# A change to a kernel

A Trainium2 kernel in raw Bass. Each change is traced through the code before it is run; then its result is given, and at the end why.

## The inputs

From the reference program:

~~~python
kernel_name = 'mk_gnn_ffn_d2_gnn_r8_9377a1'
~~~

The reference program's inputs, by name, type and shape:

~~~text
x: float32 [6250, 256]
src: int32 [100000]
dst: int32 [100000]
edge_weight: float32 [100000]
L0_gnn_w_nbr: float32 [256, 256]
L0_gnn_w_own: float32 [256, 256]
L0_gnn_bias: float32 [256]
L0_ffn_Wr: float32 [256, 8]
L0_ffn_br: float32 [8]
L0_ffn_ln_g: float32 [8, 256]
L0_ffn_ln_b: float32 [8, 256]
L0_ffn_W1: float32 [8, 256, 1024]
L0_ffn_b1: float32 [8, 1024]
L0_ffn_W2: float32 [8, 1024, 256]
L0_ffn_b2: float32 [8, 256]
L1_gnn_W: float32 [3, 256, 256]
L1_gnn_b: float32 [3, 256]
L1_gnn_gamma: float32 [3, 256]
L1_gnn_beta: float32 [3, 256]
L1_ffn_W_fx: float32 [256, 512]
L1_ffn_b_fx: float32 [512]
L1_ffn_W_x: float32 [256, 512]
L1_ffn_b_x: float32 [512]
L1_ffn_W_slice: float32 [64, 64]
L1_ffn_b_slice: float32 [64]
L1_ffn_W_q: float32 [64, 64]
L1_ffn_W_k: float32 [64, 64]
L1_ffn_W_v: float32 [64, 64]
L1_ffn_W_out: float32 [512, 256]
L1_ffn_b_out: float32 [256]
L1_ffn_temperature: float32 [1, 8, 1, 1]
~~~

## The kernel

This version passes the check below. Parts that the changes do not touch are left out, as marked.

~~~python
from contextlib import ExitStack
import concourse.bass as bass
from concourse import mybir
P = 128
F32 = mybir.dt.float32
I32 = mybir.dt.int32
U32 = mybir.dt.uint32
ALU = mybir.AluOpType
ACT = mybir.ActivationFunctionType
AX = mybir.AxisListType
EPS = 1e-5
N = 6250
D = 256
KD = D // P
NT = -(-N // P)
LAST = N - (NT - 1) * P
TG = 7
NG = NT // TG
E = 100000
ET = -(-E // P)
EC = -(-ET // P)
STEPS = ET + NT - 1
HALF = STEPS // 2
U = 10
NB = STEPS // U
OH = 5
AW = D + 1
FAR = 1 << 27
NE = 8
HID = 1024
HJ = HID // P
BR = 2 * P
NBLK = (2 * N + NE * (BR - 1)) // BR
NBLK += NBLK % 2
SLOTS = NBLK * BR
LAYERS = 3
HEADS = 8
DH = 64
GS = 64
PAIRS = HEADS // 2
PRM = KD + KD + HJ
def build(nc, ins, out, dram):
    with ExitStack() as top:
        def sb(name, shape, dt=F32, ctx=top):
            return ctx.enter_context(nc.sbuf_tensor(name, shape, dt))
        def pb(name, ctx, shape=(P, 512), dt=F32):
            return ctx.enter_context(nc.psum_tensor(name, list(shape), dt))
        def sem(name):
            return top.enter_context(nc.semaphore(name))
        c = dict(ident=sb("ident", [P, P]), eps=sb("eps", [P, 1]), valid=sb("valid", [P, NT]), X=sb("X", [P, NT, D]))
        with ExitStack() as g:
            c.update(
                lane=sb("lane", [P, P], F32, g), ACC=sb("ACC", [P, NT, AW], F32, g),
                ones_row=sb("ones_row", [P, NT], F32, g),
                step_src=sb("step_src", [P, STEPS], I32, g), step_dst=sb("step_dst", [P, STEPS], F32, g),
                step_w=sb("step_w", [P, STEPS], F32, g), step_off=sb("step_off", [P, STEPS], I32, g),
                dinv=sb("dinv", [P, NT], F32, g),
            )
            prepare(nc, ins, dram, c, sb, pb, sem)
            first_layer(nc, ins, dram, c, sb, pb, sem)
            mixture(nc, ins, dram, c, sb, pb, sem)
            convolutions(nc, ins, dram, c, sb, pb, sem)
        slices(nc, ins, out, c, sb, pb, sem)
def prepare(nc, ins, dram, c, sb, pb, sem):
    full = (EC - 1) * P * P
    rows = (E - full) // P
    rest = E - full - rows * P
    with ExitStack() as ctx:
        src_i = sb("src_i", [P, EC, P], I32, ctx)
        dst_i = sb("dst_i", [P, EC, P], I32, ctx)
        w_f = sb("w_f", [P, EC, P], F32, ctx)
        src_f = sb("src_f", [P, EC, P], F32, ctx)
        dst_f = sb("dst_f", [P, EC, P], F32, ctx)
        tile_f = sb("tile_f", [P, EC, P], F32, ctx)
        ends_i = sb("ends_i", [P, 2, EC], I32, ctx)
        ends_b = sb("ends_b", [P, 2, EC], I32, ctx)
        ends_f = sb("ends_f", [P, 2, EC], F32, ctx)
        start_f = sb("start_f", [P, 2, EC], F32, ctx)
        step_i = sb("step_i", [P, STEPS], F32, ctx)
        sel = sb("sel", [P, EC, STEPS], F32, ctx)
        ge = sb("ge", [P, 2, STEPS], F32, ctx)
        tmp = sb("tmp", [P, STEPS], F32, ctx)
        tmp2 = sb("tmp2", [P, STEPS], F32, ctx)
        ps = [pb(f"pp{k}", ctx) for k in range(8)]
        s_clear = sem("p_clear")
        s_const = sem("p_const")
        s_x = sem("p_x")
        s_edges = sem("p_edges")
        s_ends = sem("p_ends")
        s_cast = sem("p_cast")
        s_start = sem("p_start")
        s_ge = sem("p_ge")
        s_sel = sem("p_sel")
        s_mm = sem("p_mm")
        s_out = sem("p_out")
        def by_tile(a, t):
            return [(t[:, 0:EC - 1, :], a[0:full].rearrange("(c p e) -> p c e", p=P, e=P)),
                    (t[0:rows, EC - 1, :], a[full:full + rows * P].rearrange("(p e) -> p e", e=P)),
                    (t[rows:rows + 1, EC - 1, 0:rest], a[full + rows * P:E].rearrange("(p e) -> p e", p=1))]
        def heads(a, t, shift):
            o = shift * P
            r = rows - shift
            out = [(t[:, shift, 0:EC - 1], a[o:o + full].rearrange("(c p e) -> p c e", p=P, e=P)[:, :, 0]),
                   (t[0:r, shift, EC - 1:EC], a[o + full:o + full + r * P].rearrange("(p e) -> p e", e=P)[:, 0:1]),
                   (t[r:r + 1, shift, EC - 1:EC], a[full + rows * P:full + rows * P + 1].rearrange("(p e) -> p e", p=1))]
            return out
        block = ctx.enter_context(nc.Block())
        @block.sync
        def _(sp):
            sp.wait_ge(s_clear, 5)
            for t, a in (*by_tile(ins["dst"], dst_i), *by_tile(ins["src"], src_i),
                         *by_tile(ins["edge_weight"], w_f)):
                sp.dma_start(t, a).then_inc(s_edges, 16)
            for t, a in (*heads(ins["dst"], ends_i, 0), *heads(ins["dst"], ends_i, 1)):
                sp.dma_start(t, a, allow_slow_non_contiguous=True).then_inc(s_ends, 16)
        @block.scalar
        def _(act):
            act.wait_ge(s_clear, 5)
            x = ins["x"]
            act.dma_start(c["X"][:, 0:NT - 1, :], x[0:(NT - 1) * P, :].rearrange("(t p) d -> p t d", p=P)).then_inc(s_x, 16)
            act.dma_start(c["X"][0:LAST, NT - 1, :], x[(NT - 1) * P:N, :]).then_inc(s_x, 16)
            act.wait_ge(s_x, 32)
        @block.gpsimd
        def _(g):
            nc.gpsimd.iota(step_i[:, :], [[1, STEPS]], base=0, channel_multiplier=0,
                           allow_small_or_imprecise_dtypes=True).then_inc(s_const, 1)
            nc.gpsimd.iota(tile_f[:, :, :], [[P, EC], [0, P]], base=0, channel_multiplier=1,
                           allow_small_or_imprecise_dtypes=True).then_inc(s_const, 1)
            nc.gpsimd.iota(c["lane"][:, :], [[1, P]], base=0, channel_multiplier=0,
                           allow_small_or_imprecise_dtypes=True).then_inc(s_const, 1)
            nc.gpsimd.memset(c["ident"][:, :], 0.0).then_inc(s_const, 1)
            g.wait_ge(s_const, 4)
            nc.gpsimd.affine_select(out=c["ident"][:, :], in_=c["ident"][:, :], compare_op=ALU.not_equal,
                                    fill=1.0, base=0, pattern=[[-1, P]], channel_multiplier=1).then_inc(s_const, 1)
        @block.vector
        def _(v):
            v.memset(dst_i[:, EC - 1, :], -1).then_inc(s_clear, 1)
            v.memset(src_i[:, EC - 1, :], 0).then_inc(s_clear, 1)
            v.memset(w_f[:, EC - 1, :], 0.0).then_inc(s_clear, 1)
            v.memset(ends_i[:, :, :], FAR).then_inc(s_clear, 1)
            v.memset(c["X"][:, NT - 1, :], 0.0).then_inc(s_clear, 1)
            v.memset(c["eps"][:, :], EPS)
            v.memset(c["ones_row"][:, :], 1.0)
            v.wait_ge(s_ends, 16 * 6)
            v.tensor_scalar(ends_b[:, :, :], ends_i[:, :, :], 7, None, ALU.arith_shift_right).then_inc(s_start, 1)
            v.wait_ge(s_start, 1)
            v.tensor_copy(ends_f[:, :, :], ends_b[:, :, :]).then_inc(s_start, 1)
            v.wait_ge(s_start, 2)
            v.wait_ge(s_const, 5)
            for k in range(2):
                v.tensor_tensor(start_f[:, k, :], ends_f[:, k, :], tile_f[:, :, 0], ALU.add).then_inc(s_start, 1)
            v.wait_ge(s_start, 4)
            v.tensor_scalar(start_f[:, 1, :], start_f[:, 1, :], 1.0, None, ALU.add).then_inc(s_start, 1)
            v.wait_ge(s_start, 5)
            for k in range(EC):
                if k >= 2:
                    v.wait_ge(s_sel, k - 1)
                v.tensor_scalar(ge[:, k % 2, :], step_i[:, :], start_f[:, 0, k:k + 1], None, ALU.is_ge).then_inc(s_ge, 1)
                v.wait_ge(s_ge, k + 1)
                v.scalar_tensor_tensor(out=sel[:, k, :], in0=step_i[:, :], scalar=start_f[:, 1, k:k + 1],
                                       in1=ge[:, k % 2, :], op0=ALU.is_lt, op1=ALU.mult).then_inc(s_sel, 1)
            v.wait_ge(s_edges, 16 * 9)
            v.tensor_copy(src_f[:, :, :], src_i[:, :, :]).then_inc(s_cast, 1)
            v.tensor_scalar(dst_f[:, :, :], dst_i[:, :, :], 1.0, None, ALU.add).then_inc(s_cast, 1)
            v.wait_ge(s_mm, 8)
            n = 0
            for h in range(2):
                r = slice(h * HALF, h * HALF + HALF)
                v.tensor_copy(c["step_src"][:, r], ps[0 + h][:, 0:HALF])
                v.tensor_copy(c["step_w"][:, r], ps[4 + h][:, 0:HALF])
                v.tensor_tensor(tmp[:, r], step_i[:, r], ps[6 + h][:, 0:HALF], ALU.subtract).then_inc(s_out, 1)
                n += 1
                v.wait_ge(s_out, n)
                v.tensor_scalar(c["step_off"][:, r], tmp[:, r], float(AW), None, ALU.mult)
                v.tensor_scalar(tmp2[:, r], tmp[:, r], float(-P), -1.0, ALU.mult, ALU.add).then_inc(s_out, 1)
                n += 1
                v.wait_ge(s_out, n)
                v.tensor_tensor(c["step_dst"][:, r], tmp2[:, r], ps[2 + h][:, 0:HALF], ALU.add)
        @block.tensor
        def _(pe):
            pe.wait_ge(s_const, 5)
            pe.wait_ge(s_sel, EC)
            pe.wait_ge(s_edges, 16 * 9)
            pe.wait_ge(s_cast, 2)
            for q, lst in enumerate((src_f, dst_f, w_f, tile_f)):
                for h in range(2):
                    for k in range(EC):
                        mm = pe.matmul(ps[2 * q + h][:, 0:HALF], lst[:, k, :], sel[:, k, h * HALF:(h + 1) * HALF],
                                       start=(k == 0), stop=(k == EC - 1))
                    mm.then_inc(s_mm, 1)
def settle(eng):
    eng.nop(nofuse=True)
def gather_ring(nc, c, table, sb, sem, ctx, tag):
    r = dict(
        rows=sb(f"rows_{tag}", [P, U, AW], F32, ctx), now=sb(f"now_{tag}", [P, U], I32, ctx),
        hot=sb(f"hot_{tag}", [P, OH, P], F32, ctx), table=table,
        s_now=sem(f"{tag}_now"), s_row=[sem(f"{tag}_row{u}") for u in range(U)],
        s_scaled=sem(f"{tag}_scaled"), s_hot=sem(f"{tag}_hot"), s_mm=sem(f"{tag}_mm"), s_add=sem(f"{tag}_add"),
        s_credit=sem(f"{tag}_credit"),
    )
    return r
def steps_pool(nc, c, r, g, it0):
    H = U // 2
    def body(i, it):
        for u in range(U):
            s = it * U + u
            g.wait_ge(r["s_mm"], s + 1)
            if u % H == 0:
                g.wait_ge(r["s_mm"], s + H)
                nc.gpsimd.tensor_copy(r["now"][:, u:u + H], c["step_src"][:, bass.ds(i * U + u, H)]).then_inc(r["s_now"], 1)
                g.wait_ge(r["s_now"], it * 2 + u // H + 1)
            settle(g)
            nc.gpsimd.indirect_dma_start(
                out=r["rows"][:, u, 0:D], out_offset=None, in_=r["table"][:, :],
                in_offset=bass.IndirectOffsetOnAxis(ap=r["now"][:, u:u + 1], axis=0)).then_inc(r["s_row"][u], 16)
    with g.Fori(0, NB) as i:
        body(i, i + it0)
def steps_tensor(nc, c, r, pe, psum, width, it0):
    with pe.Fori(0, NB) as i:
        it = i + it0
        for u in range(U):
            s = it * U + u
            if r["scaled"]:
                pe.wait_ge(r["s_scaled"], s + 1)
            else:
                pe.wait_ge(r["s_row"][u], it * 16 + 16)
            pe.wait_ge(r["s_hot"], s + 1)
            pe.wait_ge(r["s_add"], s + 1)
            pe.matmul(psum[u % OH][:, 0:width], r["hot"][:, u % OH, :], r["rows"][:, u, 0:width],
                      start=True, stop=True).then_inc(r["s_mm"], 1)
def steps_vector(nc, c, r, v, psum, width, it0):
    acc = c["ACC"][:, :, :].rearrange("p t d -> p (t d)")
    def hot(i, u):
        v.tensor_scalar(r["hot"][:, u % OH, :], c["lane"][:, :], c["step_dst"][:, bass.ds(i * U + u, 1)], None,
                        ALU.is_equal).then_inc(r["s_hot"], 1)
    with v.Fori(0, NB) as i:
        it = i + it0
        hot(i, 0)
        hot(i, 1)
        for u in range(U):
            s = it * U + u
            if u + 2 < U:
                hot(i, u + 2)
            off = v.value_load(c["step_off"][0:1, bass.ds(i * U + u, 1)], min_val=0, max_val=AW * (NT - 1))
            a = acc[:, bass.ds(off, width)]
            v.wait_ge(r["s_mm"], s + 1 + U)
            v.wait_ge(r["s_add"], s + OH)
            v.tensor_tensor(a, psum[u % OH][:, 0:width], a, ALU.add).then_inc(r["s_add"], 1)
def steps_scale(nc, c, r, act, it0):
    with act.Fori(0, NB) as i:
        it = i + it0
        for u in range(U):
            act.wait_ge(r["s_row"][u], it * 16 + 16)
            settle(act)
            act.activation(r["rows"][:, u, 0:D], r["rows"][:, u, 0:D], ACT.Copy,
                           scale=c["step_w"][:, bass.ds(i * U + u, 1)]).then_inc(r["s_scaled"], 1)
def credits(nc, r, v):
    v.memset(r["rows"][:, :, D:AW], 1.0).then_inc(r["s_mm"], U)
    v.memset(r["hot"][:, :, :], 0.0).then_inc(r["s_add"], OH)
def first_layer(nc, ins, dram, c, sb, pb, sem):
    with ExitStack() as ctx:
        r = gather_ring(nc, c, dram["table"], sb, sem, ctx, "a")
        r["scaled"] = True
        w = sb("w_both", [P, KD, 2 * D], F32, ctx)
        bias = sb("bias_a", [P, D], F32, ctx)
        xn = sb("xn_a", [P, TG, D], F32, ctx)
        xt = sb("xt_a", [P, TG, D], F32, ctx)
        h = sb("h_a", [P, NT, D], F32, ctx)
        stat = sb("stat_a", [P, TG, 6], F32, ctx)
        mv = sb("mv_a", [P, TG, 2], F32, ctx)
        sd = sb("sd_a", [P, TG], F32, ctx)
        rs = sb("rs_a", [P, TG], F32, ctx)
        s_w = sem("n_w")
        s_stat = sem("n_stat")
        s_mv = sem("n_mv")
        s_sd = sem("n_sd")
        s_rs = sem("n_rs")
        s_xn = sem("n_xn")
        s_T = sem("n_T")
        s_xt = sem("n_xt")
        s_M = sem("n_M")
        s_h = sem("n_h")
        s_own = sem("n_own")
        s_acc = sem("n_acc")
        s_tab = sem("n_tab")
        with ExitStack() as pc, nc.Block() as block:
            pT = [pb(f"pT_a{k}", pc) for k in range(2)]
            pN = [pb(f"pN_a{k}", pc) for k in range(3)]
            pO = [pb(f"pO_a{k}", pc) for k in range(3)]
            @block.sync
            def _(sp):
                sp.dma_start(w[:, :, 0:D], ins["L0_gnn_w_nbr"].rearrange("(k p) d -> p k d", p=P)).then_inc(s_w, 16)
                sp.dma_start(w[:, :, D:2 * D], ins["L0_gnn_w_own"].rearrange("(k p) d -> p k d", p=P)).then_inc(s_w, 16)
                sp.dma_start(bias[:, :], ins["L0_gnn_bias"].rearrange("(o d) -> o d", o=1).to_broadcast([P, D])).then_inc(s_w, 16)
                table = dram["table"].rearrange("(t p) d -> p t d", p=P)
                with sp.Fori(0, NG) as g:
                    sp.wait_ge(s_h, g * TG + TG)
                    sp.dma_start(table[:, bass.ds(g * TG, TG), :], h[:, bass.ds(g * TG, TG), :]).then_inc(s_tab, 16)
                sp.wait_ge(s_tab, 16 * NG)
            @block.vector
            def _(v):
                credits(nc, r, v)
                v.wait_ge(s_w, 48)
                with v.Fori(0, NG) as g:
                    for u in range(TG):
                        v.bn_stats(stat[:, u, :], c["X"][:, g * TG + u, :]).then_inc(s_stat, 1)
                    v.wait_ge(s_stat, g * TG + TG)
                    settle(v)
                    for u in range(TG):
                        v.bn_aggr(mv[:, u, :], stat[:, u, :]).then_inc(s_mv, 1)
                    v.wait_ge(s_sd, g + 1)
                    v.reciprocal(rs[:, :], sd[:, :]).then_inc(s_rs, 1)
                    v.wait_ge(s_rs, g + 1)
                    for u in range(TG):
                        v.wait_ge(s_M, g * TG + 1)
                        v.tensor_scalar(xn[:, u, :], c["X"][:, g * TG + u, :], mv[:, u, 0:1], rs[:, u:u + 1],
                                        ALU.subtract, ALU.mult).then_inc(s_xn, 1)
                    for u in range(TG):
                        t = g * TG + u
                        v.wait_ge(s_M, t + 2)
                        v.tensor_tensor(c["ACC"][:, t, 0:D], pO[u % 3][:, 0:D], c["X"][:, t, :], ALU.add).then_inc(s_own, 1)
                        v.wait_ge(s_own, t + 1)
                        v.tensor_tensor(c["ACC"][:, t, 0:D], c["ACC"][:, t, 0:D], bias[:, :], ALU.add).then_inc(s_acc, 1)
                v.memset(c["ACC"][:, :, D:AW], 1.0)
            @block.scalar
            def _(act):
                with act.Fori(0, NG) as g:
                    act.wait_ge(s_mv, g * TG + TG)
                    act.activation(sd[:, :], mv[:, :, 1], ACT.Sqrt, bias=c["eps"][:, 0:1]).then_inc(s_sd, 1)
                    for u in range(TG + 1):
                        if u < TG:
                            t = g * TG + u
                            act.wait_ge(s_T, t + 1)
                            act.activation(xt[:, u, :], pT[u % 2][:, 0:D], ACT.Copy).then_inc(s_xt, 1)
                        if u > 0:
                            t = g * TG + u - 1
                            act.wait_ge(s_M, t + 2)
                            settle(act)
                            act.activation(h[:, t, :], pN[(u - 1) % 3][:, 0:D], ACT.Copy).then_inc(s_h, 1)
            @block.tensor
            def _(pe):
                pe.wait_ge(s_w, 48)
                pe.matmul(pN[0][:, 0:P], c["ident"][:, :], c["ident"][:, :], start=True, stop=True).then_inc(s_M, 1)
                def turn(g, u):
                    pe.wait_ge(s_xn, g * TG + u + 1)
                    if u >= 2:
                        pe.wait_ge(s_xt, g * TG + u - 1)
                    for k in range(KD):
                        mm = pe.transpose(pT[u % 2][:, k * P:(k + 1) * P], xn[:, u, k * P:(k + 1) * P], c["ident"][:, :])
                    mm.then_inc(s_T, 1)
                with pe.Fori(0, NG) as g:
                    turn(g, 0)
                    for u in range(TG):
                        if u + 1 < TG:
                            turn(g, u + 1)
                        t = g * TG + u
                        pe.wait_ge(s_xt, t + 1)
                        if u >= 3:
                            pe.wait_ge(s_h, t - 2)
                            pe.wait_ge(s_own, t - 2)
                        for n, bank in enumerate((pN[u % 3], pO[u % 3])):
                            for k in range(KD):
                                mm = pe.matmul(bank[:, 0:D], xt[:, u, k * P:(k + 1) * P], w[:, k, n * D:(n + 1) * D],
                                               start=(k == 0), stop=(k == KD - 1))
                        mm.then_inc(s_M, 1)
        with ExitStack() as pc, nc.Block() as block:
            psum = [pb(f"pa{k}", pc) for k in range(OH)]
            @block.gpsimd
            def _(g):
                steps_pool(nc, c, r, g, 0)
            @block.scalar
            def _(act):
                steps_scale(nc, c, r, act, 0)
            @block.tensor
            def _(pe):
                steps_tensor(nc, c, r, pe, psum, AW, 0)
            @block.vector
            def _(v):
                steps_vector(nc, c, r, v, psum, AW, 0)
def wait(eng, s, value):
    if not isinstance(value, int) or value > 0:
        eng.wait_ge(s, value)
def route(nc, ins, dram, c, moe, sb, pb, sem):
    with ExitStack() as ctx:
        u1 = sb("u_r", [P, TG, D], F32, ctx)
        ut = sb("ut_r", [P, TG, D], F32, ctx)
        wr = sb("wr_r", [P, KD, NE], F32, ctx)
        br = sb("br_r", [P, NE], F32, ctx)
        lg = sb("lg_r", [P, TG, NE], F32, ctx)
        zero = sb("zero_r", [P, 2 * D], F32, ctx)
        stat = sb("stat_r", [P, TG, 6], F32, ctx)
        mv = sb("mv_r", [P, TG, 2], F32, ctx)
        sd = sb("sd_r", [P, TG], F32, ctx)
        rs = sb("rs_r", [P, TG], F32, ctx)
        t8 = sb("t8_r", [P, TG, 8], F32, ctx)
        i8 = sb("i8_r", [P, TG, 8], U32, ctx)
        dsd = sb("dsd_r", [P, NT], F32, ctx)
        s_w, s_zero, s_fill = sem("r_w"), sem("r_zero"), sem("r_fill")
        s_deg, s_stat, s_mv, s_sd, s_rs = sem("r_deg"), sem("r_stat"), sem("r_mv"), sem("r_sd"), sem("r_rs")
        s_u, s_x, s_T, s_ut, s_L, s_lg, s_top = (sem("r_u"), sem("r_x"), sem("r_T"), sem("r_ut"), sem("r_L"),
                                                 sem("r_lg"), sem("r_top"))
        pT = [pb(f"pT_r{k}", ctx) for k in range(3)]
        pL = [pb(f"pL_r{k}", ctx) for k in range(3)]
        block = ctx.enter_context(nc.Block())
        @block.sync
        def _(sp):
            sp.dma_start(wr[:, :, :], ins["L0_ffn_Wr"].rearrange("(k p) e -> p k e", p=P)).then_inc(s_w, 16)
            sp.dma_start(br[:, :], ins["L0_ffn_br"].rearrange("(o e) -> o e", o=1).to_broadcast([P, NE])).then_inc(s_w, 16)
            for e in range(NE):
                at = 0
                for name, n in (("L0_ffn_ln_g", KD), ("L0_ffn_ln_b", KD), ("L0_ffn_b1", HJ)):
                    sp.dma_start(moe["prm"][:, e, at:at + n], ins[name][e, :].rearrange("(k p) -> p k", p=P),
                                 allow_slow_non_contiguous=True).then_inc(s_w, 16)
                    at += n
            sp.wait_ge(s_zero, 1)
            sp.dma_start(dram["disp"].rearrange("(b p r) d -> p b (r d)", p=P, r=2),
                         zero[:, :].rearrange("p (o d) -> p o d", o=1).to_broadcast([P, NBLK + 1, 2 * D])).then_inc(s_fill, 16)
            sp.dma_start(dram["y"][SLOTS:SLOTS + BR, :].rearrange("(p r) d -> p (r d)", r=2), zero[:, :]).then_inc(s_fill, 16)
            sp.wait_ge(s_fill, 32)
            sp.wait_ge(s_w, 16 * (2 + 3 * NE))
        @block.vector
        def _(v):
            v.memset(zero[:, :], 0.0).then_inc(s_zero, 1)
            v.wait_ge(s_deg, 1)
            v.reciprocal(c["dinv"][:, :], dsd[:, :])
            v.wait_ge(s_w, 16 * (2 + 3 * NE))
            def normalise(g, src, dst, r, done):
                for u in range(TG):
                    v.bn_stats(stat[:, u, :], src(u)).then_inc(s_stat, 1)
                v.wait_ge(s_stat, r * TG + TG)
                settle(v)
                for u in range(TG):
                    v.bn_aggr(mv[:, u, :], stat[:, u, :]).then_inc(s_mv, 1)
                v.wait_ge(s_sd, r + 1)
                v.reciprocal(rs[:, :], sd[:, :]).then_inc(s_rs, 1)
                v.wait_ge(s_rs, r + 1)
                for u in range(TG):
                    v.tensor_scalar(dst(u), src(u), mv[:, u, 0:1], rs[:, u:u + 1],
                                    ALU.subtract, ALU.mult).then_inc(done, 1)
            with v.Fori(0, NG) as g:
                normalise(g, lambda u: c["ACC"][:, g * TG + u, 0:D], lambda u: u1[:, u, :], g * 2, s_u)
                v.wait_ge(s_u, g * TG + TG)
                normalise(g, lambda u: u1[:, u, :], lambda u: c["X"][:, g * TG + u, :], g * 2 + 1, s_x)
                for u in range(TG):
                    v.wait_ge(s_L, g * TG + u + 1)
                    v.tensor_tensor(lg[:, u, :], pL[u % 3][:, 0:NE], br[:, :], ALU.add).then_inc(s_lg, 1)
                v.wait_ge(s_lg, g * TG + TG)
                settle(v)
                for u in range(TG):
                    v.max(t8[:, u, :], lg[:, u, :]).then_inc(s_top, 1)
                v.wait_ge(s_top, g * (3 * TG) + TG)
                settle(v)
                for u in range(TG):
                    v.max_index(i8[:, u, :], t8[:, u, :], lg[:, u, :]).then_inc(s_top, 2)
                v.wait_ge(s_top, g * (3 * TG) + 3 * TG)
                settle(v)
                v.tensor_copy(moe["top"][:, bass.ds(g * TG, TG), :], t8[:, :, 0:2])
                v.tensor_copy(moe["idx"][:, bass.ds(g * TG, TG), :], i8[:, :, 0:2])
        @block.scalar
        def _(act):
            act.activation(dsd[:, :], c["ACC"][:, :, D], ACT.Sqrt).then_inc(s_deg, 1)
            with act.Fori(0, NG) as g:
                for k in range(2):
                    act.wait_ge(s_mv, (g * 2 + k) * TG + TG)
                    act.activation(sd[:, :], mv[:, :, 1], ACT.Sqrt, bias=c["eps"][:, 0:1]).then_inc(s_sd, 1)
                for u in range(TG):
                    act.wait_ge(s_T, g * TG + u + 1)
                    act.activation(ut[:, u, :], pT[u % 3][:, 0:D], ACT.Copy).then_inc(s_ut, 1)
# ... lines 469 to 471 left out
            def turn(g, u):
                pe.wait_ge(s_u, g * TG + u + 1)
                if u >= 3:
                    pe.wait_ge(s_ut, g * TG + u - 2)
                for k in range(KD):
                    mm = pe.transpose(pT[u % 3][:, k * P:(k + 1) * P], u1[:, u, k * P:(k + 1) * P], c["ident"][:, :])
                mm.then_inc(s_T, 1)
# ... lines 479 to 490 left out
def place(nc, c, moe, sb, pb, sem):
    with ExitStack() as ctx:
        EN = NE * NT
        node = sb("node", [P, NT], F32, ctx)
        blk = sb("blk", [P, NBLK + 1], F32, ctx)
        before = sb("before", [P, P], F32, ctx)
# ... lines 497 to 513 left out
        pW, pC = pb("pW", ctx), pb("pC", ctx)
        s_c, s_v, s_e, s_r, s_mm = sem("l_const"), sem("l_step"), sem("l_exp"), sem("l_gap"), sem("l_mm")
        s_m = sem("l_m")
        block = ctx.enter_context(nc.Block())
        @block.gpsimd
        def _(g):
            nc.gpsimd.iota(node[:, :], [[P, NT]], base=0, channel_multiplier=1,
                           allow_small_or_imprecise_dtypes=True).then_inc(s_c, 1)
            nc.gpsimd.iota(blk[:, :], [[1, NBLK + 1]], base=0, channel_multiplier=0,
                           allow_small_or_imprecise_dtypes=True).then_inc(s_c, 1)
            nc.gpsimd.memset(ones[:, :], 1.0).then_inc(s_c, 1)
            g.wait_ge(s_c, 3)
            nc.gpsimd.affine_select(out=before[:, :], in_=ones[:, :], compare_op=ALU.is_gt, fill=0.0,
                                    base=0, pattern=[[1, P]], channel_multiplier=-1).then_inc(s_c, 1)
        @block.scalar
        def _(act):
            act.wait_ge(s_r, 1)
            act.activation(ratio[:, :], gap[:, :], ACT.Exp).then_inc(s_e, 1)
        @block.tensor
        def _(pe):
            pe.wait_ge(s_c, 4)
            pe.wait_ge(s_m, 1)
            mf = m[:, :, :].rearrange("p e t -> p (e t)")
            pe.matmul(pW[:, 0:EN], before[:, :], mf, start=True, stop=True).then_inc(s_mm, 1)
            pe.matmul(pC[:, 0:EN], ones[:, :], mf, start=True, stop=True).then_inc(s_mm, 1)
        @block.vector
        def _(v):
            n = [0]
            def then(ins):
                ins.then_inc(s_v, 1)
                n[0] += 1
                v.wait_ge(s_v, n[0])
# ... lines 546 to 566 left out
            then(ins)
            v.wait_ge(s_mm, 2)
            then(v.tensor_copy(cnt[:, :, :], pC[:, 0:EN].rearrange("p (e t) -> p e t", e=NE)))
            for e in range(NE):
# ... lines 571 to 597 left out
def dispatch(nc, dram, c, moe, sb, sem):
    with ExitStack() as ctx:
        stage = sb("stage_d", [P, TG, D], F32, ctx)
        now = sb("now_d", [P, 2, TG], I32, ctx)
        s_now, s_stage, s_put = sem("d_now"), sem("d_stage"), sem("d_put")
        block = ctx.enter_context(nc.Block())
        @block.scalar
        def _(act):
            def body(g):
                wait(act, s_put, g * (32 * TG))
                if not isinstance(g, int):
                    settle(act)
                for u in range(TG):
                    act.activation(stage[:, u, :], c["X"][:, g * TG + u, :], ACT.Copy).then_inc(s_stage, 1)
            body(0)
            with act.Fori(1, NG) as g:
                body(g)
        @block.gpsimd
        def _(q):
            def body(g):
                wait(q, s_put, g * (32 * TG))
                if not isinstance(g, int):
                    settle(q)
                for k in range(2):
                    nc.gpsimd.tensor_copy(now[:, k, :], moe["pos"][:, k, bass.ds(g * TG, TG)]).then_inc(s_now, 1)
                q.wait_ge(s_now, g * 2 + 2)
                for u in range(TG):
                    q.wait_ge(s_stage, g * TG + u + 1)
                    settle(q)
                    for k in range(2):
                        nc.gpsimd.indirect_dma_start(
                            out=dram["disp"][:, :], out_offset=bass.IndirectOffsetOnAxis(ap=now[:, k, u:u + 1], axis=0),
                            in_=stage[:, u, :], in_offset=None).then_inc(s_put, 16)
            body(0)
            with q.Fori(1, NG) as g:
                body(g)
            q.wait_ge(s_put, NG * 32 * TG)
def experts(nc, ins, dram, c, moe, sb, pb, sem):
    with ExitStack() as ctx:
# ... lines 637 to 658 left out
        def pairs(eng, body):
            body(0)
            with eng.Fori(1, NBLK // 2) as i:
                body(i)
        @block.sync
        def _(sp):
            def tokens(b, q, use):
                wait(sp, s_T, b - 1)
                sp.dma_start(tok[:, q, :, :], rows[:, b, :, :]).then_inc(s_tok[q], 16)
            tokens(0, 0, 0)
            def body(i):
                for q in range(2):
                    b = i * 2 + q
                    e = sp.value_load(moe["expert"][0:1, bass.ds(b, 1)], min_val=0, max_val=NE - 1)
                    wait(sp, s_mm2, b - 1)
                    sp.dma_start(w1[:, q, :, :], w1_d[:, bass.ds(e, 1), :, :].rearrange("p o k h -> p (o k) h")).then_inc(s_w[q], 16)
                    sp.dma_start(w2[:, q, :, :], w2_d[:, bass.ds(e, 1), :, :].rearrange("p o j d -> p (o j) d")).then_inc(s_w[q], 16)
                    wait(sp, s_y, b * 2 - 2)
                    sp.dma_start(b2[:, q, :], b2_d[bass.ds(e, 1), :].to_broadcast([P, D])).then_inc(s_w[q], 16)
                    tokens(b + 1, 1 - q, None)
            pairs(sp, body)
        @block.vector
        def _(v):
            def inputs(b, q):
                e = v.value_load(moe["expert"][0:1, bass.ds(b, 1)], min_val=0, max_val=NE - 1)
                wait(v, s_h, b * 4 - 4)
                v.tensor_copy(prm[:, q, :], moe["prm"][:, bass.ds(e, 1), :].rearrange("p o n -> p (o n)")).then_inc(s_prm, 1)
                v.wait_ge(s_prm, b + 1)
                v.wait_ge(s_T, b + 1)
                for k in range(KD):
                    ins_ = v.tensor_scalar(xe[:, q, k, :], pT[:, k * BR:(k + 1) * BR], prm[:, q, k:k + 1],
                                           prm[:, q, KD + k:KD + k + 1], ALU.mult, ALU.add)
                ins_.then_inc(s_xe, 1)
            inputs(0, 0)
            def body(i):
                for q in range(2):
                    b = i * 2 + q
                    inputs(b + 1, 1 - q)
                    wait(v, s_st[q], i * 16)
                    if not isinstance(i, int):
                        settle(v)
                    v.wait_ge(s_mm2, b + 1)
                    for m in range(2):
                        v.tensor_tensor(y[:, q, m, :], pY[m][:, 0:D], b2[:, q, :], ALU.add).then_inc(s_y, 1)
            pairs(v, body)
        @block.scalar
        def _(act):
            def body(i):
                for q in range(2):
                    b = i * 2 + q
                    for j in range(HJ // 2):
                        act.wait_ge(s_mm1, b * (HJ // 2) + j + 1)
                        for n in range(2):
                            k = 2 * j + n
                            a = act.activation(h[:, k, :], pH[j][:, n * BR:(n + 1) * BR], ACT.Gelu,
                                               bias=prm[:, q, 2 * KD + k:2 * KD + k + 1])
                        a.then_inc(s_h, 1)
            pairs(act, body)
        @block.tensor
        def _(pe):
            def turn(b, q):
                pe.wait_ge(s_tok[q], 16)
                for m in range(2):
                    for k in range(KD):
                        mm = pe.transpose(pT[:, k * BR + m * P:k * BR + (m + 1) * P], tok[:, q, m, k * P:(k + 1) * P], c["ident"][:, :])
                mm.then_inc(s_T, 1)
            turn(0, 0)
            def body(i):
                for q in range(2):
                    b = i * 2 + q
                    pe.wait_ge(s_xe, b + 1)
                    pe.wait_ge(s_w[q], i * 48 + 48)
                    for j in range(HJ // 2):
                        for n in range(2):
                            o = (2 * j + n) * P
                            for k in range(KD):
                                mm = pe.matmul(pH[j][:, n * BR:(n + 1) * BR], w1[:, q, k, o:o + P], xe[:, q, k, :],
                                               start=(k == 0), stop=(k == KD - 1))
                        mm.then_inc(s_mm1, 1)
                    pe.wait_ge(s_tok[1 - q], i * 16 + 16 * (1 + q))
                    for m in range(2):
                        for k in range(KD):
                            mm = pe.transpose(pT[:, k * BR + m * P:k * BR + (m + 1) * P], tok[:, 1 - q, m, k * P:(k + 1) * P],
                                              c["ident"][:, :])
                    mm.then_inc(s_T, 1)
                    wait(pe, s_y, b * 2)
                    for j in range(HJ):
                        if j % 2 == 0:
                            pe.wait_ge(s_h, b * (HJ // 2) + j // 2 + 1)
                        for m in range(2):
                            mm = pe.matmul(pY[m][:, 0:D], h[:, j, m * P:(m + 1) * P], w2[:, q, j, :],
                                           start=(j == 0), stop=(j == HJ - 1))
                    mm.then_inc(s_mm2, 1)
            pairs(pe, body)
        @block.gpsimd
        def _(g):
            def body(i):
                for q in range(2):
                    b = i * 2 + q
                    g.wait_ge(s_y, b * 2 + 2)
                    settle(g)
                    g.dma_start(yrows[:, b, :, :], y[:, q, :, :]).then_inc(s_st[q], 16)
            pairs(g, body)
            for q in range(2):
                g.wait_ge(s_st[q], 16 * (NBLK // 2))
def combine(nc, dram, c, moe, sb, sem):
    with ExitStack() as ctx:
        got = sb("got_c", [P, 2, TG, D], F32, ctx)
        now = sb("now_c", [P, 2, TG], I32, ctx)
        s_now, s_sum = sem("c_now"), sem("c_sum")
        s_got = [sem(f"c_got{u}") for u in range(TG)]
        block = ctx.enter_context(nc.Block())
        @block.gpsimd
        def _(q):
            def body(g):
                wait(q, s_sum, g * (2 * TG))
                if not isinstance(g, int):
                    settle(q)
                for k in range(2):
                    nc.gpsimd.tensor_copy(now[:, k, :], moe["pos"][:, k, bass.ds(g * TG, TG)]).then_inc(s_now, 1)
                q.wait_ge(s_now, g * 2 + 2)
                settle(q)
                for u in range(TG):
                    for k in range(2):
                        nc.gpsimd.indirect_dma_start(
                            out=got[:, k, u, :], out_offset=None, in_=dram["y"][:, :],
                            in_offset=bass.IndirectOffsetOnAxis(ap=now[:, k, u:u + 1], axis=0)).then_inc(s_got[u], 16)
            body(0)
            with q.Fori(1, NG) as g:
                body(g)
        @block.vector
        def _(v):
            with v.Fori(0, NG) as g:
                for u in range(TG):
                    t = g * TG + u
                    v.wait_ge(s_got[u], g * 32 + 32)
                    v.scalar_tensor_tensor(out=c["X"][:, t, :], in0=got[:, 0, u, :], scalar=moe["wt"][:, 0, bass.ds(t, 1)],
                                           in1=c["ACC"][:, t, 0:D], op0=ALU.mult, op1=ALU.add).then_inc(s_sum, 1)
                    v.wait_ge(s_sum, t * 2 + 1)
                    v.scalar_tensor_tensor(out=c["X"][:, t, :], in0=got[:, 1, u, :], scalar=moe["wt"][:, 1, bass.ds(t, 1)],
                                           in1=c["X"][:, t, :], op0=ALU.mult, op1=ALU.add).then_inc(s_sum, 1)
def mixture(nc, ins, dram, c, sb, pb, sem):
    with ExitStack() as ctx:
        moe = dict(
            wt=sb("moe_w", [P, 2, NT], F32, ctx), pos=sb("moe_pos", [P, 2, NT], I32, ctx),
            expert=sb("moe_expert", [P, NBLK + 1], I32, ctx), top=sb("moe_top", [P, NT, 2], F32, ctx),
            idx=sb("moe_idx", [P, NT, 2], U32, ctx), prm=sb("moe_prm", [P, NE, PRM], F32, ctx),
        )
        route(nc, ins, dram, c, moe, sb, pb, sem)
        place(nc, c, moe, sb, pb, sem)
        dispatch(nc, dram, c, moe, sb, sem)
        experts(nc, ins, dram, c, moe, sb, pb, sem)
        combine(nc, dram, c, moe, sb, sem)
def convolutions(nc, ins, dram, c, sb, pb, sem):
    with ExitStack() as ctx:
# ... lines 814 to 833 left out
        def _(sp):
            sp.dma_start(w[:, :, :, :], ins["L1_gnn_W"].rearrange("l (k p) d -> p l k d", p=P)).then_inc(s_w, 16)
            for k, name in enumerate(("L1_gnn_b", "L1_gnn_gamma", "L1_gnn_beta")):
                sp.dma_start(vec[:, k, :, :], ins[name].rearrange("(o l) d -> o l d", o=1).to_broadcast([P, LAYERS, D])).then_inc(s_w, 16)
            with sp.Fori(0, LAYERS) as l:
                with sp.Fori(0, NG) as g:
                    sp.wait_ge(s_h, l * NT + g * TG + TG)
                    sp.dma_start(table[:, bass.ds(g * TG, TG), :], c["ACC"][:, bass.ds(g * TG, TG), 0:D]).then_inc(s_tab, 16)
            sp.wait_ge(s_tab, 16 * NG * LAYERS)
        @block.gpsimd
        def _(q):
            with q.Fori(0, LAYERS) as l:
                q.wait_ge(s_tab, l * (16 * NG) + 16 * NG)
                settle(q)
                steps_pool(nc, c, r, q, l * NB)
        @block.tensor
        def _(pe):
            pe.wait_ge(s_w, 64)
            pe.matmul(pM[0][:, 0:P], c["ident"][:, :], c["ident"][:, :], start=True, stop=True).then_inc(s_M, 1)
            def nodes(l):
                def turn(g, u):
                    t = g * TG + u
                    pe.wait_ge(s_xin, l * NT + t + 1)
                    if u >= 1:
                        pe.wait_ge(s_xt, l * NT + t)
                    for k in range(KD):
                        mm = pe.transpose(pT[0][:, k * P:(k + 1) * P], xin[:, u, k * P:(k + 1) * P], c["ident"][:, :])
                    mm.then_inc(s_T, 1)
                with pe.Fori(0, NG) as g:
                    turn(g, 0)
                    for u in range(TG):
# ... lines 865 to 870 left out
                        for k in range(KD):
                            mm = pe.matmul(pM[u % 2][:, 0:D], xt[:, u, k * P:(k + 1) * P],
                                           w[:, l, k, :] if isinstance(l, int) else w[:, bass.ds(l, 1), k, :].rearrange("p o d -> p (o d)"),
                                           start=(k == 0), stop=(k == KD - 1))
                        mm.then_inc(s_M, 1)
# ... lines 876 to 881 left out
        def _(act):
            def nodes(l):
                with act.Fori(0, NG) as g:
# ... lines 885 to 890 left out
                    for u in range(TG + 1):
# ... lines 892 to 894 left out
                        if u > 0:
# ... lines 896 to 898 left out
                            act.activation(c["ACC"][:, t, 0:D], pM[(u - 1) % 2][:, 0:D], ACT.Copy,
                                           scale=c["dinv"][:, bass.ds(t, 1)]).then_inc(s_h, 1)
            nodes(0)
            with act.Fori(1, LAYERS) as l:
# ... lines 903 to 907 left out
        def _(v):
            credits(nc, r, v)
            v.wait_ge(s_w, 64)
            def moments(n, src):
                for u in range(TG):
                    v.bn_stats(stat[:, u, :], src(u)).then_inc(s_stat, 1)
                v.wait_ge(s_stat, n * TG + TG)
                settle(v)
                for u in range(TG):
                    v.bn_aggr(mv[:, u, :], stat[:, u, :]).then_inc(s_mv, 1)
                v.wait_ge(s_sd, n + 1)
                v.reciprocal(rs[:, :], sd[:, :]).then_inc(s_rs, 1)
                v.wait_ge(s_rs, n + 1)
            def row(k, l):
                return vec[:, k, bass.ds(l, 1), :].rearrange("p o d -> p (o d)")
            def epilogue(l, g):
                n = l * NG + g
                for u in range(TG):
                    t = g * TG + u
                    v.scalar_tensor_tensor(out=z[:, u, :], in0=c["ACC"][:, t, 0:D], scalar=c["dinv"][:, bass.ds(t, 1)],
                                           in1=row(0, l), op0=ALU.mult, op1=ALU.add).then_inc(s_z, 1)
                v.wait_ge(s_z, n * TG + TG)
# ... lines 930 to 960 left out
def slices(nc, ins, out, c, sb, pb, sem):
    with ExitStack() as ctx:
        wc = sb("wc", [P, KD, HEADS * GS], F32, ctx)
        bc = sb("bc", [P, HEADS * GS], F32, ctx)
        SWT = sb("SWT", [P, NT, HEADS * GS], F32, ctx)
        mo = sb("mo", [P, PAIRS, D], F32, ctx)
        diag = sb("diag", [P, 4, P], F32, ctx)
        sums = sb("sums", [P, PAIRS, AW], F32, ctx)
        fold_weights(nc, ins, c, wc, bc, diag, sb, pb, sem)
        slice_nodes(nc, c, wc, bc, SWT, sums, sb, pb, sem)
        attend(nc, ins, c, diag, sums, mo, sb, pb, sem)
        project(nc, ins, out, c, SWT, mo, sb, pb, sem)
def fold_weights(nc, ins, c, wc, bc, diag, sb, pb, sem):
    with ExitStack() as ctx:
# ... lines 975 to 983 left out
        pB = pb("pB_f", ctx)
        s_zero, s_in, s_xt, s_T, s_mm, s_v = (sem("f_zero"), sem("f_in"), sem("f_xt"), sem("f_T"), sem("f_mm"), sem("f_v"))
        s_mask = sem("f_mask")
        NIN = 2 * 4 + 4
        block = ctx.enter_context(nc.Block())
        @block.sync
        def _(sp):
            sp.wait_ge(s_zero, 1)
            for n, name in enumerate(("L1_ffn_W_slice", "L1_ffn_W_q", "L1_ffn_W_k", "L1_ffn_W_v")):
                for a in range(2):
                    sp.dma_start(diag[a * DH:(a + 1) * DH, n, a * DH:(a + 1) * DH], ins[name]).then_inc(s_in, 16)
            sp.dma_start(wx[:, :, :], ins["L1_ffn_W_x"].rearrange("(k p) n -> p k n", p=P)).then_inc(s_in, 16)
            sp.dma_start(bx[:, :], ins["L1_ffn_b_x"].rearrange("(a p) -> p a", p=P), allow_slow_non_contiguous=True).then_inc(s_in, 16)
            sp.dma_start(bs[:, :], ins["L1_ffn_b_slice"].rearrange("(o g) -> o g", o=1).to_broadcast([P, GS])).then_inc(s_in, 16)
            sp.dma_start(tp[:, :], ins["L1_ffn_temperature"].rearrange("o h a b -> o (h a b)").to_broadcast([P, HEADS])).then_inc(s_in, 16)
        @block.gpsimd
        def _(g):
            nc.gpsimd.affine_select(out=c["X"][:, NT - 1, :], in_=c["X"][:, NT - 1, :], compare_op=ALU.is_ge,
                                    fill=0.0, base=LAST - 1, pattern=[[0, D]], channel_multiplier=-1).then_inc(s_mask, 1)
        @block.vector
        def _(v):
# ... lines 1005 to 1015 left out
            v.wait_ge(s_v, 3)
            v.wait_ge(s_mm, KD + 1)
            for h in range(HEADS):
                cols = slice(h * GS, (h + 1) * GS)
# ... lines 1020 to 1028 left out
        def _(pe):
# ... lines 1030 to 1034 left out
            for k in range(KD):
                pe.wait_ge(s_xt, k + 1)
                for a in range(PAIRS):
                    mm = pe.matmul(pW[k][:, a * P:(a + 1) * P], wxt[:, k, a, :], diag[:, 0, :], start=True, stop=True)
                mm.then_inc(s_mm, 1)
            pe.wait_ge(s_v, 1)
            for a in range(PAIRS):
                mm = pe.matmul(pB[:, a * P:(a + 1) * P], bxb[:, a, :], diag[:, 0, :], start=True, stop=True)
            mm.then_inc(s_mm, 1)
def slice_nodes(nc, c, wc, bc, SWT, sums, sb, pb, sem):
    SW = HEADS * GS
    R = 3
    with ExitStack() as ctx:
# ... lines 1048 to 1066 left out
        block = ctx.enter_context(nc.Block())
        def heads(ap):
            return ap.rearrange("p (h g) -> p h g", h=HEADS)
        @block.vector
        def _(v):
            v.memset(zero[:, :], 0.0).then_inc(s_zero, 1)
            v.memset(z[:, :, :], 0.0).then_inc(s_z, 1)
            def logits(g, u):
                t = g * TG + u
                x = u % R
                v.wait_ge(s_L, t + 1)
                v.tensor_tensor(z[:, x, :], pL[u % 2][:, :], bc[:, :], ALU.add).then_inc(s_z, 1)
                v.wait_ge(s_z, t + 2)
                v.tensor_reduce(red[:, x, 0, :], heads(z[:, x, :]), AX.X, ALU.max).then_inc(s_max, 1)
                v.wait_ge(s_max, t + 1)
                v.tensor_tensor(heads(z[:, x, :]), heads(z[:, x, :]),
                                red[:, x, 0, :].rearrange("p (h o) -> p h o", o=1).to_broadcast([P, HEADS, GS]),
                                ALU.subtract).then_inc(s_sub, 1)
# ... lines 1085 to 1099 left out
            with v.Fori(0, NG) as g:
# ... lines 1101 to 1109 left out
                v.wait_ge(s_S, g * TG + 1)
                v.tensor_copy(un[:, :, D:AW].rearrange("p u o -> p (u o)"), c["valid"][:, bass.ds(g * TG, TG)])
                for u in range(TG):
                    v.tensor_scalar(un[:, u, 0:D], c["X"][:, g * TG + u, :], mv[:, u, 0:1], rs[:, u:u + 1],
# ... lines 1114 to 1183 left out
def attend(nc, ins, c, diag, sums, mo, sb, pb, sem):
    with ExitStack() as ctx:
# ... lines 1186 to 1203 left out
        HALVES = [slice(0, DH), slice(DH, 2 * DH)]
        def flat(x):
            return x[:, :, :].rearrange("p a n -> p (a n)")
        @block.sync
        def _(sp):
            sp.dma_start(wfx[:, :, :], ins["L1_ffn_W_fx"].rearrange("(k p) n -> p k n", p=P)).then_inc(s_in, 16)
            sp.dma_start(bfx[:, :], ins["L1_ffn_b_fx"].rearrange("(o n) -> o n", o=1).to_broadcast([P, HEADS * DH])).then_inc(s_in, 16)
            sp.dma_start(wo[:, :, :], ins["L1_ffn_W_out"].rearrange("(a p) d -> p a d", p=P)).then_inc(s_in, 16)
        @block.tensor
        def _(pe):
            def done(n, fn):
                pe.wait_ge(s_v, n)
                for a in range(PAIRS):
                    mm = fn(a)
                mm.then_inc(s_pe, 1)
# ... lines 1219 to 1224 left out
            def tokens(a):
                for k in range(KD):
                    mm = pe.matmul(bank[2][:, cols[a]], st[:, k, a, :], wfx[:, k, cols[a]], start=(k == 0), stop=(k == KD - 1))
                return mm
            done(1, tokens)
            done(2, lambda a: pe.transpose(bank[3][:, cols[a]], tok[:, a, :], c["ident"][:, :]))
            def qkv(a):
                pe.matmul(bank[4][:, cols[a]], diag[:, 1, :], tokT[:, a, :], start=True, stop=True)
                pe.matmul(bank[5][:, cols[a]], diag[:, 2, :], tokT[:, a, :], start=True, stop=True)
                return pe.matmul(bank[6][:, cols[a]], tokT[:, a, :], diag[:, 3, :], start=True, stop=True)
# ... lines 1235 to 1240 left out
        def _(act):
            act.wait_ge(s_exp, 1)
            act.activation(sc[:, :, :], sc[:, :, :], ACT.Exp).then_inc(s_exp, 1)
# ... lines 1244 to 1247 left out
            def then(i):
                i.then_inc(s_c, 1)
                n[0] += 1
                v.wait_ge(s_c, n[0])
# ... lines 1252 to 1283 left out
            def wide(k):
                return red[:, k, :].rearrange("p (a o) -> p a o", o=1).to_broadcast([P, PAIRS, DH])
# ... lines 1286 to 1300 left out
def project(nc, ins, out, c, SWT, mo, sb, pb, sem):
    with ExitStack() as ctx:
        bo = sb("bo_o", [P, D], F32, ctx)
        wt = sb("wt_o", [P, TG, HEADS * GS], F32, ctx)
        pO = [pb(f"pO_o{k}", ctx) for k in range(TG)]
        s_in, s_wt, s_b, s_mm, s_x, s_out = sem("o_in"), sem("o_wt"), sem("o_b"), sem("o_mm"), sem("o_x"), sem("o_out")
        block = ctx.enter_context(nc.Block())
        @block.sync
        def _(sp):
            sp.dma_start(bo[:, :], ins["L1_ffn_b_out"].rearrange("(o d) -> o d", o=1).to_broadcast([P, D])).then_inc(s_in, 16)
            rows = out[0:(NT - 1) * P, :].rearrange("(t p) d -> p t d", p=P)
            with sp.Fori(0, NG - 1) as g:
                sp.wait_ge(s_x, g * TG + TG)
                sp.dma_start(rows[:, bass.ds(g * TG, TG), :], c["X"][:, bass.ds(g * TG, TG), :]).then_inc(s_out, 16)
            sp.wait_ge(s_x, NT)
            sp.dma_start(rows[:, (NG - 1) * TG:NT - 1, :], c["X"][:, (NG - 1) * TG:NT - 1, :]).then_inc(s_out, 16)
            sp.dma_start(out[(NT - 1) * P:N, :], c["X"][0:LAST, NT - 1, :]).then_inc(s_out, 16)
            sp.wait_ge(s_out, 16 * (NG + 1))
        @block.scalar
        def _(act):
            def body(g):
                for u in range(TG):
                    wait(act, s_mm, (g - 1) * TG + u + 1)
                    if not isinstance(g, int):
                        settle(act)
                    act.activation(wt[:, u, :], SWT[:, g * TG + u, :], ACT.Copy).then_inc(s_wt, 1)
            body(0)
            with act.Fori(1, NG) as g:
                body(g)
        @block.tensor
        def _(pe):
            def body(g):
                for u in range(TG):
                    t = g * TG + u
                    pe.wait_ge(s_wt, t + 1)
                    wait(pe, s_x, t - TG + 1)
                    for a in range(PAIRS):
                        mm = pe.matmul(pO[u][:, 0:D], wt[:, u, a * P:(a + 1) * P], mo[:, a, :], start=(a == 0), stop=(a == PAIRS - 1))
                    mm.then_inc(s_mm, 1)
            body(0)
            with pe.Fori(1, NG) as g:
                body(g)
        @block.vector
        def _(v):
            v.wait_ge(s_in, 16)
            with v.Fori(0, NG) as g:
                for u in range(TG):
                    t = g * TG + u
                    v.tensor_tensor(c["X"][:, t, :], c["X"][:, t, :], bo[:, :], ALU.add).then_inc(s_b, 1)
                for u in range(TG):
                    t = g * TG + u
                    v.wait_ge(s_b, t + 1)
                    v.wait_ge(s_mm, t + 1)
                    v.tensor_tensor(c["X"][:, t, :], pO[u][:, 0:D], c["X"][:, t, :], ALU.add).then_inc(s_x, 1)
_INS = ['x', 'src', 'dst', 'edge_weight', 'L0_gnn_w_nbr', 'L0_gnn_w_own', 'L0_gnn_bias',
# ... lines 1356 to 1359 left out
def kernel(**inputs):
# ... lines 1361 to 1366 left out
    for name in _INS:
        a = _np.ascontiguousarray(inputs[name])
        arrays[f"in_{name}"] = a
        ins[name] = nc.dram_tensor(f"in_{name}", a.shape, _mybir.dt.from_np(a.dtype), kind="ExternalInput").ap()
    out = nc.dram_tensor("out_0", (N, D), _mybir.dt.float32, kind="ExternalOutput").ap()
    dram = {name: nc.dram_tensor(name, (rows, D), _mybir.dt.float32, kind="Internal").ap()
# ... lines 1373 to 1377 left out
~~~

## The check

Each version is built for the chip and then run in the instruction-level simulator with its race detector on. The run must end, and the outputs must be finite and agree with the reference within bounds. A version can fail by a data race, a semaphore race, a deadlock, NaN or inf, wrong values, a read of memory that it has not written, or a refusal by the build. The simulator fills memory that was never written with NaN and refuses most reads of bytes that still belong to an earlier tile.

## Change 1, to the kernel above

~~~diff
--- before.py
+++ after.py
@@ -196,7 +196,7 @@
         hot=sb(f"hot_{tag}", [P, OH, P], F32, ctx), table=table,
         s_now=sem(f"{tag}_now"), s_row=[sem(f"{tag}_row{u}") for u in range(U)],
         s_scaled=sem(f"{tag}_scaled"), s_hot=sem(f"{tag}_hot"), s_mm=sem(f"{tag}_mm"), s_add=sem(f"{tag}_add"),
-        s_credit=sem(f"{tag}_credit"),
+        s_read=sem(f"{tag}_read"),
     )
     return r
 def steps_pool(nc, c, r, g, it0):
@@ -206,13 +206,14 @@
             s = it * U + u
             g.wait_ge(r["s_mm"], s + 1)
             if u % H == 0:
-                g.wait_ge(r["s_mm"], s + H)
+                g.wait_ge(r["s_read"], s + H)
                 nc.gpsimd.tensor_copy(r["now"][:, u:u + H], c["step_src"][:, bass.ds(i * U + u, H)]).then_inc(r["s_now"], 1)
                 g.wait_ge(r["s_now"], it * 2 + u // H + 1)
             settle(g)
             nc.gpsimd.indirect_dma_start(
                 out=r["rows"][:, u, 0:D], out_offset=None, in_=r["table"][:, :],
-                in_offset=bass.IndirectOffsetOnAxis(ap=r["now"][:, u:u + 1], axis=0)).then_inc(r["s_row"][u], 16)
+                in_offset=bass.IndirectOffsetOnAxis(ap=r["now"][:, u:u + 1], axis=0),
+                engine_sem=r["s_read"]).then_inc(r["s_row"][u], 16)
     with g.Fori(0, NB) as i:
         body(i, i + it0)
 def steps_tensor(nc, c, r, pe, psum, width, it0):
@@ -257,6 +258,7 @@
 def credits(nc, r, v):
     v.memset(r["rows"][:, :, D:AW], 1.0).then_inc(r["s_mm"], U)
     v.memset(r["hot"][:, :, :], 0.0).then_inc(r["s_add"], OH)
+    v.memset(r["now"][:, :], 0).then_inc(r["s_read"], U)
 def first_layer(nc, ins, dram, c, sb, pb, sem):
     with ExitStack() as ctx:
         r = gather_ring(nc, c, dram["table"], sb, sem, ctx, "a")
~~~

### Trace

1. The diff in order.
 - `gather_ring`: `s_credit` becomes `s_read`, so the semaphore count is unchanged.
 - `steps_pool`, before the refill of half of `now`: the wait on `s_mm` at `s + H` becomes a wait on `s_read` at the same value.
 - The gather gains `engine_sem=r["s_read"]` beside its `.then_inc(r["s_row"][u], 16)`.
 - `credits`: a Vector memset of `now` (int32 [P, 10]) adds U = 10 to `s_read`.

2. Constants: ET = 782, NT = 49, STEPS = 830, U = 10, H = 5, NB = 83. `s_credit` appears in no printed line besides its definition. Parts of `convolutions` are left out.

3. First trip, it = 0. At u = 0 Pool needs `s_mm` >= 1 and `s_read` >= 5; the credits give 10 on each. At u = 5 it needs `s_read` >= 10, again met by the credit. The first write of `now` on Pool follows a wait that only the memset's increment can meet, so memset and `tensor_copy` are ordered. The memset writes integer 0 into an int32 SBUF tile on Vector, which is legal, and its increment by U has the form of the `s_mm` credit.

4. Does the second trip refill `now[:, 0:5]` too early? At it = 1, u = 0, s = 10, so the wait is `s_read` >= 15: credit 10 plus five gathers. Taking the engine semaphore as one increment per gather once Pool has finished with the offsets, the fifth increment belongs to gather 4, the last reader of columns 0 to 4. At u = 5 the wait is 20, which covers gathers 5 to 9, the readers of columns 5 to 9. The numbers match exactly.

5. Can a different increment meet the wait for 15? Gathers 5 to 9 are already issued by then and add to the same semaphore. All ten are Pool instructions. The Trainium skill's account of SWDGE has Q7 cores build the descriptors, and it calls the GpSimd queue strict FIFO, per Q7 core. That supports increments in gather order, if the increment is posted at the end of generation. The skill does not describe this `engine_sem` operand, so its size and moment remain an assumption. An increment of 16, or one posted at issue, would let the copy overtake gathers 1 to 4, since `s_mm` >= 11 covers only gather 0.

6. Middle and last trips. At it = 40, u = 5: s = 405, wait 410 = 10 + 400, all gathers through trip 39. At it = 82, u = 5: s = 825, wait 830 = 10 + 820, all gathers through trip 81. No wait asks for gathers not yet issued, so Pool cannot lock itself here.

7. The removed wait also held back row buffers. Is `rows[:, u, :]` still safe? `g.wait_ge(r["s_mm"], s + 1)` precedes every gather. At it = 1, u = 3, s = 13 and `s_mm` >= 14 means matmul 3 has finished with that row. `s_row[3]` gets its second 16 only after that matmul, which was itself behind the first 16, directly or through `s_scaled`. Each row semaphore still has one transfer in flight.

8. Does the copy still precede its gathers? `s_now` is waited at `it * 2 + u // H + 1`: 1 and 2 in trip 0, 3 and 4 in trip 1. The five gathers of each half follow this wait and `settle(g)`. The completion wait covers the offset read across Q7 cores.

9. Layers. `convolutions` prints `credits(nc, r, v)` before its loops and `steps_pool(nc, c, r, q, l * NB)`. For l = 1, s starts at 830 and the wait is 835 = 10 + 825, which covers gathers up to 824 of the previous layer, the last users of columns 0 to 4. Its Vector credit is in the same block as Pool, and Pool waits for it. `s_tab` still guards the table ahead of each layer.

10. Legality of the new operand: the gather is issued from Pool with offsets in SBUF int32, as it was. Completion stays at 16 on `s_row[u]`, a DMA multiple. `s_read` is a separate semaphore for the engine side. Nothing printed shows a rule against it.

11. Weighing. The riskiest access is the `tensor_copy` into `now[:, u:u + H]` while gathers 1 to 4 of the half may still be reading offsets. `g.wait_ge(r["s_read"], s + H)` closes it, provided the engine increment is one per gather and follows the offset read. The credit arithmetic fits that meaning on every trip. The forecast is a pass; the leading alternative is a data race on `now`, should the offset read be counted until DMA completion.

Verdict before the run: it passes the check (chance of passing: 68 in 100).

### Result

The version failed with a data race.

~~~text
RaceCondition: Single-core race (core 0)
WRITE(now_a) without proper synchronization with prior op READ(now_a) that updates a_row1 to 16, but this WRITE only waited on a_row1 >= 0.
Prior Instruction I-690 :  PL DMACopy out=[dt.float32@rows_a_set+257:[[2570, 128], [1, 256]]] in=[dt.float32@table_set:[[256, 6272], [1, 256]], dt.int32@now_a_set+1:[[10, 128], [1, 1]], R[Pool_last_index_688]] queue=qPoolDynamic mode=Copy oob_is_err=True cce_op=AluOpType.bypass single_packet=False ant_dge_precooked=False  update:S[a_row1]+=16 update:S[a_read]++1
Current Instruction I-670 :  PL TensorCopy out=[dt.int32@now_a_set:[[10, 128], [1, 5]]] in=[dt.int32@step_src_set:R[Pool_tmp_673][[830, 128], [1, 5]]]  update:S[a_now]++1
~~~

## Trying a fix

Step 11 names this race as its alternative: gather 1 (I-690) reads now_a until a_row1 gets 16, its a_read increment proves nothing of that read, and the refill I-670 relies on a_read alone. A repair can use a count after completion; `steps_tensor` awaits that before each matmul, on either ring, so PE can post.

~~~diff
--- before.py
+++ after.py
@@ -213,6 +213,5 @@
             nc.gpsimd.indirect_dma_start(
                 out=r["rows"][:, u, 0:D], out_offset=None, in_=r["table"][:, :],
-                in_offset=bass.IndirectOffsetOnAxis(ap=r["now"][:, u:u + 1], axis=0),
-                engine_sem=r["s_read"]).then_inc(r["s_row"][u], 16)
+                in_offset=bass.IndirectOffsetOnAxis(ap=r["now"][:, u:u + 1], axis=0)).then_inc(r["s_row"][u], 16)
     with g.Fori(0, NB) as i:
         body(i, i + it0)
@@ -226,4 +225,5 @@
             else:
                 pe.wait_ge(r["s_row"][u], it * 16 + 16)
+            pe.nop(nofuse=True).then_inc(r["s_read"], 1)
             pe.wait_ge(r["s_hot"], s + 1)
             pe.wait_ge(r["s_add"], s + 1)
~~~

Each PE nop follows the wait on `s_row`, direct or through `s_scaled`, so `s_read` at 15 means gathers 0 to 4 have landed. One increment per gather keeps the credit arithmetic, and later nops follow the counted ones. The nop precedes the matmul and needs no later gather, so no lock is expected. The main risk is whether a nop accepts `then_inc` and the detector follows it; a pass is likely. Chance of passing: 84 in 100.

The patched version passed the check.

The run confirms that a nop posting `s_read` after PE's row wait orders the refill; it was not run on a chip. The patch cures the fault and keeps a separate count ahead of the matmul. It gives up `engine_sem`, and a nop still follows PE's `s_hot` and `s_add` waits for earlier rows. "relies on a_read alone" is false: `g.wait_ge(r["s_mm"], s + 1)` also precedes the copy, and covers gather 0. "On either ring" is printed in full only for the ring of `first_layer`: the lines that build the ring of `convolutions` and call `steps_tensor` on it are left out, so for that ring the repair rests on the run.

## Why change 1 failed

The checker holds a gather's offset read open until its completion semaphore is full; that rule comes from the message. Before the change, `g.wait_ge(r["s_mm"], s + H)` counted matmuls, each behind the completion of its own row, so all five readers of the refilled columns were covered. Whether a chip would be harmed is unclear (not run): by the Trainium skill's account of SWDGE, Q7 cores compute the descriptors.

The trace in hindsight. The forecast was wrong, though the trace stood next to the fault. Step 4 was the turning point: "Taking the engine semaphore as one increment per gather once Pool has finished with the offsets". The count of one is right, as `update:S[a_read]++1` shows. What was not checked is whether that increment ends the read for the checker. Where step 4 says that the wait for 20 "covers gathers 5 to 9", and step 9 that the wait for 835 "covers gathers up to 824", the count is right, but those increments do not show the checker that the offset reads are over.

Step 5 leaned on the FIFO order of the GpSimd queue, which says how increments line up, not that an offset read is over. The same step had the decisive arithmetic: `s_mm` >= 11 covers only gather 0. Step 11 ranked the right outcome second.

The patched version leaves the refill's wait value and the credit as they were and changes who posts the count. So the arithmetic of steps 4 and 6 was sound, and the source of the increment was the fault.

To carry over. When a refill of an indirect DMA's offset buffer stops waiting on something that follows the DMA's completion semaphore, check for each column refilled that its last gather is proved complete; this checker holds the offset read open until that semaphore is full, whatever an `engine_sem` counts.
